# A change to a kernel

A Trainium2 kernel in raw Bass. Each change is traced through the code before it is run; then its result is given, and at the end why.

## The inputs

From the reference program:

~~~python
kernel_name = 'mk_prb_d1_jaxref_r4_88d2cc'
~~~

The reference program's inputs, by name, type and shape:

~~~text
L0_attn_x: float32 [16, 512, 256]
L0_attn_Wq: float32 [256, 256]
L0_attn_Wk: float32 [256, 256]
L0_attn_Wv: float32 [256, 256]
L0_attn_Wo: float32 [256, 256]
L0_attn_qn_w: float32 [16]
L0_attn_kn_w: float32 [16]
L0_ffn_centroids: float32 [8, 256]
L0_ffn_ln_g: float32 [256]
L0_ffn_ln_b: float32 [256]
L0_ffn_w1: float32 [8, 256, 1024]
L0_ffn_b1: float32 [8, 1024]
L0_ffn_w2: float32 [8, 1024, 256]
L0_ffn_b2: float32 [8, 256]
~~~

## The kernel

This version passes the check below. Parts that the changes do not touch are left out, as marked.

~~~python
import numpy as np
import concourse.bass as bass
from concourse import mybir
from contextlib import ExitStack
F32 = mybir.dt.float32
F32R = mybir.dt.float32r
BF16 = mybir.dt.bfloat16
I32 = mybir.dt.int32
U32 = mybir.dt.uint32
ALU = mybir.AluOpType
ACT = mybir.ActivationFunctionType
AX = mybir.AxisListType
B, N, D = 16, 512, 256
# ... lines 14 to 17 left out
P = 128
NT = T // P
CH = N // P
# ... lines 21 to 44 left out
XB = 3
# ... lines 46 to 81 left out
def scored(at):
    if at == 2 * (B - SCORE_FROM):
        return B - 1
    return SCORE_FROM + at // 2 if at in range(0, 2 * (B - 1 - SCORE_FROM), 2) else None
# ... lines 86 to 88 left out
def qk_at(nb, i):
    return PERIODS * (nb - 2) + 6 + i if i < 2 else PERIODS * (nb - 1) + i - 2
# ... lines 91 to 100 left out
def attention_and_routing(nc, a, out, k, ctx):
# ... lines 102 to 113 left out
    def sem(name):
        return ctx.enter_context(nc.semaphore(name))
# ... lines 116 to 130 left out
    xb = [sb(f"xb{i}", [P, CH, D]) for i in range(XB)]
    st = [sb(f"st{i}", [P, CH, 6]) for i in range(2)]
    mv = [sb(f"mv{i}", [P, CH, 2]) for i in range(2)]
    xshift = sb("xshift", [P, CH])
    veps = [sb(f"veps{i}", [P, CH]) for i in range(2)]
    rstd = [sb(f"rstd{i}", [P, CH]) for i in range(2)]
# ... lines 137 to 148 left out
    ssq = sb("ssq", [P, 64])
    lg = sb("lg", [P, 64])
    rs = [sb(f"rs{u}", [P, 64]) for u in range(2)]
    full = sb("full", [P, 2, N])
    hi = sb("hi", [P, 2, N], F32R)
    lo = sb("lo", [P, 2, N], F32R)
    stack = {n: [sb(f"st{n}{u}", [P, 4, N], F32R) for u in range(2)] for n in "qk"}
# ... lines 156 to 183 left out
    zero = sb("zero", [P, NT])
# ... lines 185 to 190 left out
    slot_div = sb("slot_div", [P, NT], I32)
    slot_p = sb("slot_p", [P, NT], BF16)
    slot_t = sb("slot_t", [P, NT], BF16)
    iota = sb("iota", [P, P])
    iota_h = sb("iota_h", [P, NT], BF16)
    S = [ps(f"S{i}", [P, 2, N]) for i in range(2)]
    pv = ps("pv", [P, N])
    W = [ps(f"W{i}", [P, N]) for i in range(2)]
    R = ps("R", [P, N])
    c_w = {n: sem(f"c_load_{n}") for n in "qkvo"}
# ... lines 201 to 208 stand in the diff
    s_proj, s_raw, s_sq, s_ssq, s_lg, s_rs, s_rk, s_rsq, s_rq, s_full, s_hi, s_lo = (
        sem(f"s_{n}") for n in ("proj", "raw", "sq", "ssq", "lg", "rs", "rk", "rsq", "rq", "full", "hi", "lo"))
    s_part = {(n, part): sem(f"s_part_{n}_{part}") for n in "qk" for part in ("hi", "lo")}
    s_stack = [sem(f"s_stack{u}") for u in range(2)]
    s_vp, s_v, s_qk, s_exp, s_pv, s_oT, s_rden, s_otok, s_on, s_onh, s_onl, s_wo, s_ao = (
        sem(f"s_{n}") for n in ("vp", "v", "qk", "exp", "pv", "oT", "rden", "otok", "on", "onh", "onl", "wo", "ao"))
    s_out = [sem(f"s_out{i}") for i in range(2)]
    g_mm, g_red, g_neg, g_turn, g_shf, g_shh, g_shl, g_out, g_in, g_zero = (
        sem(f"g_{n}") for n in ("mm", "red", "neg", "turn", "shf", "shh", "shl", "out", "in", "zero"))
    r_split, r_key, r_ge, r_pc, r_cnt, r_dg, r_best, r_ch, r_tie, r_sel, r_rank, r_place, r_last, r_iota, r_eq, r_hot, r_order, r_kept = (
        sem(f"r_{n}") for n in ("split", "key", "ge", "pc", "cnt", "dg", "best", "ch", "tie", "sel", "rank", "place", "last",
                                "iota", "eq", "hot", "order", "kept"))
    land = {n: xT[6 + i][:, 0, :].rearrange("p (d f) -> p d f", d=KD) for i, n in enumerate("qkvo")}
    offb = onf[:, 0:KD * P].rearrange("p (d f) -> p d f", d=KD)
    hot_p, hot_t = ([xT[8 + i // 2][:, i % 2, :].bitcast(BF16) if j == 0 else xT[6 + i // 2][:, i % 2, :].bitcast(BF16)
                     for i in range(HOT)] for j in range(2))
    hot_p, hot_t = ([h.rearrange("p (t q s) -> p t q s", t=COLS // 2, s=2) for h in hs] for hs in (hot_p, hot_t))
    hot_e = [xb[0][:, i, :].bitcast(BF16).rearrange("p (t q s) -> p t q s", t=COLS // 2, s=2) for i in range(2)]
    iota_r = xb[0][:, 2, 0:P].bitcast(BF16).rearrange("p (q s) -> p q s", s=2)
    word, part = (xb[2][:, 2, NT * i:NT * (i + 1)].bitcast(I32) for i in range(2))
    low = xb[2][:, 0:2, :].rearrange("p c d -> p (c d)").rearrange("p (e t) -> p e t", e=E)
    high_key, low_key = R[:, 5 * NT:6 * NT], R[:, 6 * NT:7 * NT]
    best, rank = R[:, NT - 1:NT], R[:, 7 * NT:8 * NT]
# ... lines 232 to 238 stand in the diff
        e.dma_start(xb[m % XB][:, :, :], x_batch[m]).then_inc(s_x[m % XB], 16)
    def load_first_x(e, half):
        at = slice(2 * half, 2 * half + 2)
        e.dma_start(xb[0][:, at, :], x_batch[0][:, at, :]).then_inc((s_x[0], c_x0)[half], 16)
    def put_part(e, nb, u, n, part):
        i = "qk".index(n)
        done = 2 * (2 * nb + u) + (1 if n == "k" else 2)
        e.wait_ge(s_hi if part == "hi" else s_lo, done)
        if nb and part == "hi" and n == "k":
            e.wait_ge(s_stack[u], 96 * nb)
        e.dma_start(parts_dram[u, i, ("hi", "lo").index(part)],
                    (hi if part == "hi" else lo)[:, i, :].bitcast(F32)).then_inc(s_part[n, part], 16)
    def put_parts(e, nb, u):
        for n in "kq":
            put_part(e, nb, u, n, "hi")
            put_part(e, nb, u, n, "lo")
    def stack_rows(e, u, n, part, r, pairs=slice(0, 4), done=None):
        src = parts_dram[u, "qk".index(n), part].rearrange("(p e) n -> e p n", e=2 * DH)
        e.dma_start(stack[n][u][r:P:4, pairs, :].bitcast(F32), src[:, pairs, :]).then_inc(done or s_stack[u], 16)
    def get_stack(e, nb, u):
        if nb:
            e.wait_ge(s_qk, HS * (nb - 1) + 16 * u + 16)
        elif u:
            e.wait_ge(c_blank, 1)
        half = 16 * (2 * nb + u + 1)
        e.wait_ge(s_part["k", "hi"], half)
        stack_rows(e, u, "k", 0, 0)
        stack_rows(e, u, "k", 0, 2)
        e.wait_ge(s_part["k", "lo"], half)
        stack_rows(e, u, "k", 1, 1)
        e.wait_ge(s_part["q", "hi"], half)
        stack_rows(e, u, "q", 0, 0)
# ... lines 271 to 292 stand in the diff
        put_part(e, 0, 0, "q", "lo")
        e.wait_ge(s_part["k", "hi"], 16)
        e.wait_ge(s_part["k", "lo"], 16)
        e.wait_ge(s_part["q", "hi"], 16)
        e.wait_ge(s_part["q", "lo"], 16)
        stack_rows(e, 0, "k", 0, 0, then)
        stack_rows(e, 0, "k", 0, 2, then)
        stack_rows(e, 0, "k", 1, 1, then)
        stack_rows(e, 0, "q", 0, 0, then)
        stack_rows(e, 0, "q", 0, 1, then)
        stack_rows(e, 0, "q", 1, 2, then)
    def shift_sync(e, n, u):
        at = [(i, h, 64 * h + 4 * i + 3) for i in range(2) for h in range(2)]
        src = [shift_dram[i].rearrange("(p e c) q -> e p (c q)", e=2, c=CH) for i in range(2)]
        e.dma_start(shift_dram.rearrange("i r (a b) -> (i r a) b", b=NT), zero[:, :]).then_inc(g_zero, 16)
        e.wait_ge(g_zero, 80 * n + 16)
        for i, h, row in at:
            e.dma_start(stack["q"][u][row:row + 1, :, :].bitcast(F32), src[i][h:h + 1]).then_inc(g_zero, 16)
# ... lines 311 to 315 left out
        for i, h, row in at:
            e.dma_start(stack["q"][u][row:row + 1, :, :].bitcast(F32), src[i][h:h + 1]).then_inc(g_in, 16)
        e.wait_ge(g_in, 64 * (n + 1))
    def sync_program(e, x):
# ... lines 320 to 326 left out
        for dst, src in ((tokens[:, :], a["tokens"]), (cand[:, :, :], a["cand"]), (iota[:, :], a["iota"])):
            e.dma_start(dst, src).then_inc(c_table, 16)
# ... lines 329 to 332 left out
        for b in range(B):
            nb = b + 1
            with e.If(needed > 0):
                shift_sync(e, 2 * b, 0)
            put_parts(e, b, 1)
            get_stack(e, b, 1)
            with e.If(needed > 0):
                shift_sync(e, 2 * b + 1, 1)
            if nb < B:
                put_parts(e, nb, 0)
                get_stack(e, nb, 0)
            if b == B - 2:
# ... lines 345 to 350 stand in the diff
            e.wait_ge(s_sT, m)
        to = S[m][:, d, :] if m < 2 else R[:, :]
        for c in range(CH):
            ins = e.transpose(to[:, c * P:(c + 1) * P], xb[m % XB][:, c, d * P:(d + 1) * P], k["ident"][:, :])
        ins.then_inc(s_turn, 1)
    def score_x(e, m):
        e.wait_ge(s_xT, 2 * m + 2)
        if m == 0:
            e.wait_ge(c_gain, 2)
        elif m == 1:
# ... lines 361 to 367 left out
    def project_qk(e, nb, i):
        u, n = i // 2, "qk"[i % 2]
        e.wait_ge(s_xl, 1 if nb == 0 else 2 * nb + 2)
        if i >= 2:
            e.wait_ge(s_raw, 4 * nb + turn_of(nb, i) - 1)
        elif nb >= 3:
            e.wait_ge(s_ao, 2 * (nb - 3) + i + 1)
        elif nb:
            e.wait_ge(s_v, 2 * (nb - 1) + turn_of(nb - 1, i) + 1)
        for j in range(6):
            d, (pw, px) = j // 3, PRODUCTS[j % 3]
            if nb == 0 and j == 3:
                e.wait_ge(s_xl, 2)
            ins = e.matmul(W[i % 2][:, :], w[n][pw][:, d, u * P:(u + 1) * P], (xh, xl)[px][nb % 2][:, d, :],
                           start=(j == 0), stop=(j == 5))
        ins.then_inc(s_proj, 1)
# ... lines 384 to 402 left out
        for c in range(2):
            at = (2 * i + c) * P
            for j in range(6):
                u, (px, pw) = j // 3, PRODUCTS[j % 3]
                ins = e.matmul(W[i][:, c * D:(c + 1) * D], (onh, onl)[px][:, u, at:at + P], w["o"][pw][:, u, :],
                               start=(j == 0), stop=(j == 5))
        ins.then_inc(s_wo, 1)
    def heads(e, b, hs):
        n = HS * b + hs
# ... lines 412 to 419 stand in the diff
        if n >= 2:
            e.wait_ge(s_exp, n - 1)
        for h in range(2):
            ins = e.matmul(S[n % 2][:, h, :], stack["k"][u][64 * h:64 * h + 64, p, c * P:(c + 1) * P],
                           stack["q"][u][64 * h:64 * h + 64, p, :], start=True, stop=True)
        ins.then_inc(s_qk, 1)
    def weigh(e, t):
        b, u, g, c = t // 16, t // 8 % 2, t // 4 % 2, t % 4
        e.wait_ge(s_exp, 2 * t + 2)
# ... lines 429 to 432 left out
        if t == 0:
            e.wait_ge(c_ocs, 1)
# ... lines 435 to 438 left out
    def shift_tensor(e, n, u):
        e.wait_ge(g_zero, 80 * (n + 1))
        for i in range(16):
# ... lines 442 to 444 left out
            for h in range(2):
                ins = e.matmul(S[i % 2][:, h, :], stack["q"][u][64 * h:64 * h + 64, p, c * P:(c + 1) * P],
                               stack["k"][u][64 * h:64 * h + 64, p, :], start=True, stop=True)
# ... lines 448 to 452 left out
    def route_tensor(e, ex, i):
# ... lines 454 to 463 left out
        elif i < STEPS:
# ... lines 465 to 477 left out
    def tensor_program(e, x):
# ... lines 479 to 481 left out
        for i in (1, 0, 3, 2):
            e.wait_ge(c_hi, 2 - i % 2)
            e.wait_ge(c_lo, 2 - i % 2)
            project_qk(e, 0, i)
# ... lines 486 to 491 left out
        project_v(e, 0, 0)
        score_x(e, 0)
        e.wait_ge(c_offb, 1)
        e.wait_ge(c_pv, 1)
        for d in range(KD):
            ins = e.matmul(pv[:, 0:E], offb[:, d, :], cent[:, d, :], start=(d == 0), stop=(d == KD - 1))
        ins.then_inc(c_oc, 1)
        e.wait_ge(c_below, 3)
        e.wait_ge(c_pool, 1)
# ... lines 501 to 508 stand in the diff
                at = PERIODS * b + kk
                if kk % 4 == 0:
# ... lines 511 to 525 stand in the diff
                    heads(e, b, 4 * kk + 1)
                    heads(e, b, 4 * kk + 2)
                if at:
                    weigh(e, 2 * at - 1)
                if scored(at - 3) is not None:
                    score_x(e, scored(at - 3))
                if at == PERIODS * B - 2:
                    x["turn"](e, 0, 0)
                    x["turn"](e, 0, 1)
                if not lean:
                    heads(e, b, 4 * kk + 2)
                heads(e, b, 4 * kk + 3)
                for m in (nb, nb + 1):
                    for i in range(4):
                        if m < B and qk_at(m, i) == at:
                            project_qk(e, m, i)
# ... lines 542 to 550 left out
                if scored(at - 1) is not None:
                    turn_x(e, scored(at - 1), 0)
                if scored(at - 2) is not None:
                    turn_x(e, scored(at - 2), 1)
# ... lines 555 to 577 left out
    def blank_stack(e):
        e.wait_ge(c_zero, 1)
        e.activation(stack["q"][1][:, :, :], zero[:, 0:1].unsqueeze(2).broadcast_to([P, 4, N]),
                     ACT.Copy).then_inc(c_blank, 1)
    def later_square(e, n):
        e.wait_ge(s_raw, 4 - n)
        e.wait_ge(c_ssq if n else s_ssq, 1)
        e.activation(sq[:, n, :], raw[1][:, n, :], ACT.Square).then_inc(s_sq, 1)
    def second_norm(e, cs):
        for c in cs:
            if c == 0:
                e.wait_ge(c_shift, 2)
                e.wait_ge(s_x[1], 16)
# ... lines 591 to 596 stand in the diff
            e.activation(xT[m][:, d, :], S[m][:, d, :], ACT.Copy).then_inc(s_xT, 1)
    def first_square(e, n):
        e.wait_ge(s_raw, 2 - n)
        e.activation(sq[:, n, :], raw[0][:, n, :], ACT.Square).then_inc(s_sq, 1)
    def first_inverse_rms(e, n):
        at = slice(32 * n, 32 * n + 32)
        summed, logs, done = (c_ssq, c_lg, c_rs) if n else (s_ssq, s_lg, s_rs)
        e.wait_ge(summed, 1)
        e.activation(lg[:, at], ssq[:, at], ACT.Ln, bias=eps_rms[:, 0:1], scale=1.0 / DH).then_inc(logs, 1)
        e.wait_ge(logs, 1)
        e.activation(rs[0][:, at], lg[:, at], ACT.Exp, scale=-0.5).then_inc(done, 1)
    def first_round(e, n):
        e.wait_ge(s_full, 2 - n)
        e.wait_ge(c_col, 1)
        e.activation(hi[:, n, :], full[:, n, :], ACT.Copy, scale=1.0 if n else wq_col[:, 0:1]).then_inc(s_hi, 1)
    def inverse_rms(e, nb, u):
        n = 2 * nb + u
        e.wait_ge(s_ssq, n + 1)
        if n:
            e.wait_ge(s_rs, n)
        e.activation(lg[:, :], ssq[:, :], ACT.Ln, bias=eps_rms[:, 0:1], scale=1.0 / DH).then_inc(s_lg, 1)
        e.wait_ge(s_lg, n + 1)
        if nb:
            e.wait_ge(s_rq, n - 1)
        e.activation(rs[u][:, :], lg[:, :], ACT.Exp, scale=-0.5).then_inc(s_rs, 1)
# ... lines 622 to 634 left out
    def scalar_program(e, x):
# ... lines 636 to 644 left out
        keep_first(e, 0)
        e.wait_ge(c_w["o"], 16)
        e.activation(w["o"][0][:, :, :], land["o"], ACT.Copy).then_inc(c_hi, 1)
        load_x(e, 3)
        first_square(e, 1)
        second_norm(e, (0, 1))
        first_inverse_rms(e, 1)
        second_norm(e, (2,))
        first_square(e, 0)
        second_norm(e, (3,))
        first_inverse_rms(e, 0)
        first_round(e, 1)
        round_first(e, 1)
# ... lines 658 to 669 stand in the diff
                at = PERIODS * b + kk
                if scored(at - 2) is not None:
                    evict_xT(e, scored(at - 2), 0)
                if scored(at - 3) is not None:
                    evict_xT(e, scored(at - 3), 1)
                    if scored(at - 3) + XB < B:
# ... lines 676 to 683 stand in the diff
                if at == 0:
                    load_x(e, 4)
# ... lines 686 to 691 stand in the diff
        x["first_gelus"](e)
        for i in range(2):
            evict_o(e, B - 1, i)
            put_out(e, B - 1, i)
    def moments(e, m):
# ... lines 697 to 702 stand in the diff
            ins = e.bn_stats(st[m % 2][:, c, :], xb[m % XB][:, c, :])
        ins.then_inc(s_bn, 1)
        e.wait_ge(s_bn, m + 1)
        for c in range(CH):
            ins = e.bn_aggr(mv[m % 2][:, c, :], st[m % 2][:, c, :])
        ins.then_inc(s_mv, 1)
        e.wait_ge(s_mv, m + 1)
        if m >= 2:
            e.wait_ge(s_rstd, m - 1)
# ... lines 712 to 718 stand in the diff
    def second_variance(e, m):
        i, n = m % 2, 3 * m
        if m >= 2:
            e.wait_ge(s_rstd2, m - 1)
        e.tensor_tensor(var2[i][:, :], rstd[i][:, :], rstd[i][:, :], ALU.mult).then_inc(s_v2, 1)
        e.wait_ge(s_v2, n + 1)
        e.tensor_tensor(var2[i][:, :], var2[i][:, :], mv[i][:, :, 1], ALU.mult).then_inc(s_v2, 1)
        e.wait_ge(s_v2, n + 2)
        e.tensor_scalar(var2[i][:, :], var2[i][:, :], LN_EPS, None, ALU.add).then_inc(s_v2, 1)
    def split_first(e, m):
        for d in range(KD):
            e.wait_ge(c_xh[m], d + 1)
            e.tensor_tensor(xl[m][:, d, :], S[m][:, d, :], xh[m][:, d, :].bitcast(F32), ALU.subtract).then_inc(s_xl, 1)
# ... lines 732 to 734 left out
    def first_sums(e, n):
        e.wait_ge(s_sq, 2 - n)
        e.tensor_reduce(ssq[:, 32 * n:32 * n + 32], sq[:, n, :].rearrange("p (r d) -> p r d", d=DH), AX.X,
                        ALU.add).then_inc(c_ssq if n else s_ssq, 1)
    def first_rest(e, n):
        e.wait_ge(s_hi, 2 - n)
        e.scalar_tensor_tensor(lo[:, n, :], full[:, n, :], 1.0 if n else wq_col[:, 0:1], hi[:, n, :].bitcast(F32),
                               ALU.mult, ALU.subtract).then_inc(s_lo, 1)
    def keep_score(e, m):
        e.wait_ge(s_sc, m + 1)
        if m:
            e.wait_ge(s_sm, m)
        e.transpose(sT[:, :, :].rearrange("p c e -> p (c e)"), R[:, 0:P]).then_inc(s_sT, 1)
        e.wait_ge(s_sT, m + 1)
        e.wait_ge(s_rstd2, m + 1)
        if m:
            e.wait_ge(s_score, m)
        e.tensor_tensor(sm[:, :, :], sT[:, :, 0:E], rstd2[m % 2][:, :].unsqueeze(2).broadcast_to([P, CH, E]),
                        ALU.mult).then_inc(s_sm, 1)
        e.wait_ge(s_sm, m + 1)
        e.tensor_tensor(scores[:, :, CH * m:CH * (m + 1)].rearrange("p e c -> p c e"), sm[:, :, :],
                        oc[:, :].unsqueeze(1).broadcast_to([P, CH, E]), ALU.add).then_inc(s_score, 1)
    def turn_raw(e, nb, i):
        u, n = i // 2, i % 2
        e.wait_ge(s_proj, 4 * nb + turn_of(nb, i) + 1)
        if nb:
            e.wait_ge(s_full, 2 * (2 * (nb - 1) + u) + 2)
        e.transpose(raw[u][:, n, :], W[n][:, :]).then_inc(s_raw, 1)
    def sum_squares(e, nb, u):
        n = 2 * nb + u
        e.wait_ge(s_sq, 2 * n + 2)
        if n:
            e.wait_ge(s_lg, n)
        e.tensor_reduce(ssq[:, :], sq[:, :, :].rearrange("p n (r d) -> p (n r) d", d=DH), AX.X, ALU.add).then_inc(s_ssq, 1)
    def turn_back(e, nb, u, n):
        done = 2 * nb + u
        if n == "k":
            e.wait_ge(s_rk, done + 1)
        else:
            e.wait_ge(s_rq, done + 1)
        if done:
            e.wait_ge(s_lo, 2 * (done - 1) + (1 if n == "k" else 2))
        i = "qk".index(n)
        e.transpose(full[:, i, :], raw[u][:, i, :]).then_inc(s_full, 1)
# ... lines 779 to 798 left out
    def shift_vector(e, n):
# ... lines 800 to 804 left out
        e.tensor_scalar(mx[:, :, :, :], mx[:, :, :, :], -1.0, None, ALU.mult).then_inc(g_neg, 1)
# ... lines 806 to 811 left out
    def split_scores(e, ex, j):
        bits, words, parts = word, scores[:, ex, :].bitcast(I32), part
# ... lines 814 to 819 left out
        elif j == 1:
            e.wait_ge(r_split, 6 * ex + 1)
            e.tensor_tensor(bits, bits, words, ALU.bitwise_xor).then_inc(r_split, 1)
        elif j == 2:
            e.wait_ge(r_split, 6 * ex + 2)
            e.tensor_scalar(parts, bits, LOW_BITS, None, ALU.arith_shift_right).then_inc(r_split, 1)
        elif j == 3:
            e.wait_ge(r_split, 6 * ex + 3)
            e.tensor_scalar(scores[:, ex, :], parts, UNIT, None, ALU.mult).then_inc(r_split, 1)
# ... lines 829 to 832 left out
    def ask(e, ex, i):
        n = STEPS * ex + i
        if i == 0:
# ... lines 836 to 838 left out
            e.scalar_tensor_tensor(high_key, taken[:, :], TAKEN, scores[:, ex, :], ALU.mult, ALU.add).then_inc(r_key, 1)
            e.memset(best[:, :], START).then_inc(r_key, 1)
            e.wait_ge(r_key, 4 * ex + 2)
        elif i == HIGH_STEPS:
# ... lines 843 to 854 left out
    def answer(e, ex, i):
# ... lines 856 to 859 left out
        e.scalar_tensor_tensor(best[:, :], digit[:, :], STEP[i], best[:, :], ALU.mult, ALU.add).then_inc(r_best, 1)
# ... lines 861 to 867 left out
    def choose_ties(e, ex):
        e.wait_ge(r_tie, ex + 1)
        e.tensor_scalar(need[:, :], R[:, 0:1], -1.0, float(C), ALU.mult, ALU.add).then_inc(r_place, 1)
        e.tensor_tensor_scan(csum[:, 1:1 + NT], R[:, 2 * NT:3 * NT], zero[:, :], 0.0, ALU.add, ALU.add).then_inc(r_place, 1)
# ... lines 872 to 874 left out
        e.scalar_tensor_tensor(tie[:, :], rank[:, :], need[:, 0:1], eq[:, :], ALU.is_lt, ALU.mult).then_inc(r_place, 1)
# ... lines 876 to 879 left out
    def place(e, ex):
# ... lines 881 to 885 left out
        e.tensor_tensor_scan(csum[:, 1:1 + NT], R[:, 2 * NT:3 * NT], zero[:, :], 0.0, ALU.add, ALU.add).then_inc(r_place, 1)
# ... lines 887 to 889 left out
        e.scalar_tensor_tensor(rank[:, :], rank[:, :], float(C * ex), sel[:, :], ALU.add, ALU.mult).then_inc(r_place, 1)
        e.wait_ge(r_place, n + 3)
        e.tensor_tensor(slot[:, :], slot[:, :], rank[:, :], ALU.add).then_inc(r_place, 1)
    def rest(e):
        e.wait_ge(r_sel, 2 * (E - 1))
        e.tensor_scalar(sel_last[:, :], taken[:, :], -1.0, 1.0, ALU.mult, ALU.add).then_inc(r_last, 1)
    def place_rest(e):
        e.wait_ge(r_rank, E)
        e.wait_ge(r_place, 8 * (E - 1))
        e.tensor_tensor_scan(csum[:, 1:1 + NT], R[:, 4 * NT:5 * NT], zero[:, :], 0.0, ALU.add, ALU.add).then_inc(r_last, 1)
# ... lines 900 to 902 left out
        e.scalar_tensor_tensor(rank_last[:, :], rank_last[:, :], float(C * (E - 1)), sel_last[:, :], ALU.add, ALU.mult).then_inc(r_last, 1)
# ... lines 904 to 912 left out
    def order_columns(e, i):
# ... lines 914 to 927 left out
        e.tensor_scalar(hot_t[i % HOT][:, :, 0:NT, :], hot_e[i % 2], tokens[:, 0:1], None, ALU.mult)
        e.tensor_tensor(hot_t[i % HOT][:, :, NT:2 * NT, :], hot_e[i % 2], pair(iota_h, NT), ALU.mult).then_inc(r_hot, 1)
    def keep_order(e):
# ... lines 931 to 933 left out
        e.scalar_tensor_tensor(k["order_rows"][:, :], R[:, NT:2 * NT], float(P), slot[:, :], ALU.mult, ALU.add).then_inc(r_kept, 1)
    def vector_program(e, x):
        e.memset(stack["q"][0][:, :, :].bitcast(F32), 0.0).then_inc(c_dve, 1)
# ... lines 937 to 939 left out
        e.memset(zero[:, :], 0.0).then_inc(c_zero, 1)
        e.memset(centg[:, :, :], 0.0).then_inc(c_gain, 1)
        moments(e, 0)
# ... lines 943 to 946 left out
        e.scalar_tensor_tensor(wq_row[:, :], qk_row[:, 0, :], SCALE, qk_row[:, 1, :], ALU.mult, ALU.mult).then_inc(c_wq, 1)
        e.scalar_tensor_tensor(wq_col[:, :], qk_col[:, 0:1], SCALE, qk_col[:, 1:2], ALU.mult, ALU.mult).then_inc(c_col, 1)
        e.wait_ge(c_gain, 1)
        e.tensor_tensor(centg[:, :, 0:E], cent[:, :, :], k["gain"][:, :].unsqueeze(2).broadcast_to([P, KD, E]),
                        ALU.mult).then_inc(c_gain, 1)
# ... lines 952 to 954 left out
        e.wait_ge(c_flag, 1)
        e.tensor_scalar(flag[:, :], flag_f[:, :], SAFE_BOUND / DH, None, ALU.is_gt).then_inc(c_flag, 1)
        split_first(e, 0)
        moments(e, 1)
        turn_raw(e, 0, 1)
        split_weights(e, "v")
        first_sums(e, 1)
        turn_raw(e, 0, 0)
        second_variance(e, 0)
# ... lines 964 to 983 stand in the diff
            nb = b + 1
            for kk in range(PERIODS):
                at = PERIODS * b + kk
                if kk % 4 == 0:
# ... lines 988 to 997 stand in the diff
                    e.wait_ge(c_table, 16 * TABLES)
                    e.memset(taken, 0.0)
                    for j in range(5):
                        split_scores(e, 0, j)
                if ex is not None and i == 0 and ex:
                    choose_ties(e, ex - 1)
                if ex is not None and i == 1 and ex:
                    place(e, ex - 1)
                if ex is not None and ex < E - 1:
                    if i:
                        answer(e, ex, i - 1)
                    if i < STEPS:
                        ask(e, ex, i)
                    else:
                        choose(e, ex)
                if ex == E - 1 and i == 0:
                    rest(e)
                if ex == E - 1 and i == 1:
                    place_rest(e)
                for m in (nb, nb + 1):
                    for i in range(4):
                        if m < B and qk_at(m, i) + 1 == at and at:
                            turn_raw(e, m, i)
                if scored(at) is not None and at:
                    moments(e, scored(at))
                if scored(at - 1) is not None:
                    norm_x(e, scored(at - 1))
# ... lines 1025 to 1033 stand in the diff
                if b and kk == 1:
                    turn_o(e, b - 1, 1)
                if kk == 5:
                    turn_o(e, b, 0)
                if b and kk == 0:
                    denominators(e, b - 1, 3)
                if kk in (2, 4, 6):
                    denominators(e, b, kk // 2 - 1)
                for u in range(2):
                    if nb < B and back_at(nb, u) == at:
                        turn_back(e, nb, u, "k")
                        turn_back(e, nb, u, "q")
# ... lines 1046 to 1064 left out
                if nb == B and kk == 6:
                    for d in range(KD):
                        x["first_affine"](e, d)
                    for d in range(KD):
                        x["split_n"](e, 0, d)
                if nb == B and kk == 7:
                    x["first_scale"](e, 1)
        denominators(e, B - 1, 3)
        turn_o(e, B - 1, 1)
    def first_power(e, m):
# ... lines 1075 to 1085 stand in the diff
        if m >= 2:
            e.wait_ge(s_sm, m - 1)
        e.tensor_tensor(rstd2[m % 2][:, :], var2[m % 2][:, :], k["half"][:, 0:CH], ALU.pow).then_inc(s_rstd2, 1)
    def split_x(e, nb):
        src, i = xT[nb % XRING], nb % 2
        e.wait_ge(s_xT, 2 * nb + 2)
        if nb >= 2:
            e.wait_ge(s_vp, 2 * (nb - 1))
        e.tensor_copy(xh[i][:, :, :], src[:, :, :]).then_inc(s_xh, 1)
        e.wait_ge(s_xh, nb - 1)
        for d in range(KD):
            e.tensor_tensor(xl[i][:, d, :], src[:, d, :], xh[i][:, d, :].bitcast(F32), ALU.subtract).then_inc(s_xl, 1)
    def square(e, nb, i):
# ... lines 1099 to 1102 left out
        e.tensor_tensor(sq[:, n, :], raw[u][:, n, :], raw[u][:, n, :], ALU.mult).then_inc(s_sq, 1)
    def scale_qk(e, nb, u):
        n = 2 * nb + u
        q, kk = (raw[u][:, i, :].rearrange("p (r d) -> p r d", d=DH) for i in range(2))
        e.wait_ge(s_rs, n + 1)
        e.tensor_tensor(kk, kk, rs[u][:, 32:64].unsqueeze(2).broadcast_to([P, 32, DH]), ALU.mult).then_inc(s_rk, 1)
        e.tensor_tensor(q, q, rs[u][:, 0:32].unsqueeze(2).broadcast_to([P, 32, DH]), ALU.mult).then_inc(s_rsq, 1)
        e.wait_ge(s_rsq, n)
        e.tensor_tensor(q, q, wq_row[:, :].unsqueeze(1).broadcast_to([P, 32, DH]), ALU.mult).then_inc(s_rq, 1)
    def first_scale_qk(e):
        q, kk = (raw[0][:, i, :].rearrange("p (r d) -> p r d", d=DH) for i in range(2))
        e.wait_ge(c_rs, 1)
        e.tensor_tensor(kk, kk, rs[0][:, 32:64].unsqueeze(2).broadcast_to([P, 32, DH]), ALU.mult).then_inc(s_rk, 1)
        e.wait_ge(s_rs, 1)
        e.tensor_tensor(q, q, rs[0][:, 0:32].unsqueeze(2).broadcast_to([P, 32, DH]), ALU.mult).then_inc(s_rq, 1)
    def split_qk(e, nb, u):
        half = 2 * nb + u
        for i, n in ((1, "k"), (0, "q")):
            done = 2 * half + 2 - i
            e.wait_ge(s_full, done)
# ... lines 1123 to 1129 stand in the diff
                e.wait_ge(s_part[n, "lo"], 16 * half)
            e.tensor_tensor(lo[:, i, :], full[:, i, :], hi[:, i, :].bitcast(F32), ALU.subtract).then_inc(s_lo, 1)
    def divide(e, b, q):
        n, g = 4 * b + q, q % 2
        e.wait_ge(s_rden, n + 1)
        if n >= 2:
            e.wait_ge(s_on, n // 2)
        e.tensor_tensor(otok[:, :, DH * g:DH * (g + 1)], oT[n % 2][:, :, 0:DH],
                        rden[n % 2][:, :].unsqueeze(2).broadcast_to([P, 16, DH]), ALU.mult).then_inc(s_otok, 1)
    def split_o(e, b, u):
# ... lines 1140 to 1146 left out
    def gpsimd_program(e, x):
        e.memset(k["eps_ln"][:, :], LN_EPS)
        e.memset(k["half"][:, :], -0.5).then_inc(c_below, 1)
        for i in range(2):
            e.memset(v[i][:, :, :, :], 1.0)
            ins = e.memset(stack["k"][i][:, :, :].bitcast(F32), 1.0)
        ins.then_inc(c_pool, 1)
        e.wait_ge(c_below, 1)
        first_power(e, 0)
        e.wait_ge(s_xn, 1)
        e.memset(below[:, :], 1.0).then_inc(c_below, 1)
        e.wait_ge(c_below, 2)
# ... lines 1159 to 1184 stand in the diff
                for u in range(2):
                    if nb < B and squares_at(nb, u) + 1 == at:
                        scale_qk(e, nb, u)
                if nb < B and (back_at(nb, 0) + 1 == at):
                    split_qk(e, nb, 0)
                if nb == B and kk == 2:
                    for c in range(CH):
                        x["gather"](e, 0, c)
                if kk in (2, 4, 6):
# ... lines 1194 to 1203 left out
                if nb < B and back_at(nb, 1) == at:
                    split_qk(e, nb, 1)
# ... lines 1206 to 1210 left out
    tiles = dict(xT=xT, xb=xb, xh=xh, xl=xl, stack=stack, prob=prob, sq=sq, full=full, hi=hi, lo=lo,
# ... lines 1212 to 1220 left out
def experts(nc, a, out, k, ctx, t):
    U = 2
# ... lines 1223 to 1225 left out
    G = 4
    def sb(name, shape, dt=F32):
        return ctx.enter_context(nc.sbuf_tensor(name, shape, dt))
    def sem(name):
        return ctx.enter_context(nc.semaphore(name))
# ... lines 1231 to 1238 left out
    g = [flat(t["xb"][1]), flat(t["xb"][2]), flat(t["xT"][8]), flat(t["xT"][9])]
# ... lines 1240 to 1242 left out
    nT = [t["nT"], [t["hi"], t["lo"]]]
    act = [flat(x) for x in t["act"]]
    hid = [[[t["stack"][n][u][:, j, :] for n in "kq" for j in range(4)] for u in range(2)],
# ... lines 1246 to 1251 left out
    mv = [sb(f"e_mv{u}", [P, CH, 2]) for u in range(G)]
# ... lines 1253 to 1257 left out
    xshift = [sb(f"e_xs{u}", [P, CH]) for u in range(G)]
# ... lines 1259 to 1264 left out
    f_const, f_one = sem("f_const"), sem("f_one")
    f_w1, f_w2, f_w1h, f_w1l, f_w2h, f_w2l = (sem(f"f_{n}") for n in ("w1", "w2", "w1h", "w1l", "w2h", "w2l"))
    f_b2 = [sem(f"f_b2{i}") for i in range(2)]
    f_g = [sem(f"f_g{u}") for u in range(G)]
    f_bn, f_mv, f_std, f_zs, f_zv, f_turn, f_nf, f_nh, f_nl, f_base = (
        sem(f"f_{n}") for n in ("bn", "mv", "std", "zs", "zv", "turn", "nf", "nh", "nl", "base"))
    f_up, f_act, f_hh, f_hv, f_hl, f_dn, f_y = (sem(f"f_{n}") for n in ("up", "act", "hh", "hv", "hl", "dn", "y"))
    f_rest = sem("f_rest")
    f_out = [sem(f"f_out{u}") for u in range(2)]
# ... lines 1274 to 1323 left out
    def layer_up(e, n, fc):
# ... lines 1325 to 1330 left out
        elif j % 2 == 0:
# ... lines 1332 to 1337 left out
    def layer_down(e, n, c, fc):
        if fc == 0 and CH * n + c >= 2:
            e.wait_ge(f_y, CH * n + c - 1)
        elif fc == 0 and c == 0:
# ... lines 1342 to 1350 left out
        ins = e.matmul(down[c % 2][:, 0:D], hid[n % 2][1][fc][:, tokens], both[:, 0:D], start=False, stop=(fc == NFC - 1),
                       skip_group_check=True)
# ... lines 1353 to 1382 left out
    def scale_scalar(e, n):
# ... lines 1384 to 1387 left out
        for c in range(2):
            ins = e.activation(z[:, c, :], g[u][:, c, :], ACT.Identity, bias=zshift[u][:, c:c + 1], scale=inv[u][:, 1, c:c + 1])
        ins.then_inc(f_zs, 1)
    def affine(e, n, d):
# ... lines 1392 to 1394 left out
        e.activation(nf[:, d, :], turned(n, d)[:, :], ACT.Identity, bias=k["offset"][:, d:d + 1],
                     scale=k["gain"][:, d:d + 1]).then_inc(f_nf, 1)
    def gelu(e, n, fc):
# ... lines 1398 to 1401 left out
        e.activation(act[fc % UP], up[fc % UP], ACT.Gelu_apprx_tanh,
                     bias=b1[:, n // U, fc:fc + 1]).then_inc(f_act, 1)
        if fc % 2:
# ... lines 1405 to 1407 left out
            elif n:
# ... lines 1409 to 1438 left out
    def moments(e, n, c):
        if c == 0:
            e.wait_ge(f_g[n % G], 16 * CH * (n // G + 1))
            if n:
                e.wait_ge(f_mv, n)
        ins = e.bn_stats(st[:, c, :], g[n % G][:, c, :])
        if c == CH - 1:
            ins.then_inc(f_bn, 1)
    def aggregate(e, n):
# ... lines 1448 to 1450 left out
        for c in range(CH):
            ins = e.bn_aggr(mv[n % G][:, c, :], st[:, c, :])
        ins.then_inc(f_mv, 1)
    def first_scale(e, n):
# ... lines 1455 to 1457 left out
        for c in range(CH):
            ins = e.tensor_scalar(z[:, c, :], g[n][:, c, :], mv[n][:, c, 0:1], inv[n][:, 1, c:c + 1], ALU.subtract, ALU.mult)
# ... lines 1460 to 1462 left out
    def first_affine(e, d):
# ... lines 1464 to 1466 left out
        e.tensor_scalar(nf[:, d, :], turned(0, d)[:, :], k["gain"][:, d:d + 1], k["offset"][:, d:d + 1],
                        ALU.mult, ALU.add).then_inc(f_nf, 1)
# ... lines 1469 to 1474 left out
    def scale_vector(e, n):
# ... lines 1476 to 1479 left out
        for c in range(2, CH):
            ins = e.tensor_scalar(z[:, c, :], g[u][:, c, :], mv[u][:, c, 0:1], inv[u][:, 1, c:c + 1], ALU.subtract, ALU.mult)
        ins.then_inc(f_zv, 1)
    def add_x(e, n):
# ... lines 1484 to 1488 left out
        for c in range(CH):
            e.scalar_tensor_tensor(g[u][:, c, :], g[u][:, c, :], xscale[u][:, c:c + 1], b2[ex % 2],
                                   ALU.mult, ALU.add).then_inc(f_base, 1)
    def split_n(e, n, d):
# ... lines 1493 to 1496 left out
        elif n:
            for part in t["s_part"].values():
                e.wait_ge(part, 32 * B)
# ... lines 1500 to 1502 left out
    def split_hid(e, n, fc):
# ... lines 1504 to 1506 left out
        else:
# ... lines 1508 to 1510 left out
            elif n:
# ... lines 1512 to 1515 left out
    def finish(e, n, c):
# ... lines 1517 to 1522 left out
        e.scalar_tensor_tensor(y[u][:, c, :], down[c % 2][:, D:2 * D], xshift[n % G][:, c:c + 1], g[n % G][:, c, :],
# ... lines 1524 to 1526 left out
    def first_moments(e, n):
        for c in range(CH):
            moments(e, n, c)
        aggregate(e, n)
    def vector_program(e):
# ... lines 1532 to 1539 left out
        for n in range(UNITS):
            ex = n // U
            for fc in range(NFC):
# ... lines 1543 to 1546 left out
                if n and n + 2 < UNITS and 1 <= fc <= CH:
                    moments(e, n + 2, fc - 1)
# ... lines 1549 to 1564 left out
    def gather(e, n, c):
# ... lines 1566 to 1568 left out
        elif n == 0:
# ... lines 1570 to 1581 left out
    def scales(e, n):
# ... lines 1583 to 1592 left out
        e.tensor_tensor(va[u][:, 0, :], mv[u][:, :, 1], k["eps_ln"][:, :], ALU.add).then_inc(f_std, 1)
        e.wait_ge(f_std, i + 1)
        e.tensor_tensor(va[u][:, 1, :], va[u][:, 0, :], k["eps_ln"][:, :], ALU.mult).then_inc(f_std, 1)
        e.wait_ge(f_std, i + 2)
        e.tensor_tensor(va[u][:, 1, :], va[u][:, 1, :], mv[u][:, :, 1], ALU.add).then_inc(f_std, 1)
# ... lines 1598 to 1600 left out
        e.tensor_tensor(nm[u][:, :], mv[u][:, :, 0], minus[:, :], ALU.mult).then_inc(f_std, 1)
        e.wait_ge(f_std, i + 5)
        e.tensor_tensor(zshift[u][:, :], nm[u][:, :], inv[u][:, 1, :], ALU.mult).then_inc(f_std, 1)
        e.tensor_tensor(xscale[u][:, :], inv[u][:, 0, :], one[:, :], ALU.add)
        e.tensor_tensor(xshift[u][:, :], nm[u][:, :], inv[u][:, 0, :], ALU.mult).then_inc(f_std, 1)
# ... lines 1606 to 1619 left out
def kernel(**inputs):
# ... lines 1621 to 1626 left out
    arrays = {
# ... lines 1628 to 1631 left out
        "qk_row": np.broadcast_to(np.stack([i["L0_attn_qn_w"], i["L0_attn_kn_w"]])[None], (P, 2, DH)),
        "qk_col": np.tile(np.stack([i["L0_attn_qn_w"], i["L0_attn_kn_w"]], 1), (P // DH, 1)),
# ... lines 1634 to 1654 left out
~~~

## The check

Each version is built for the chip and then run in the instruction-level simulator with its race detector on. The run must end, and the outputs must be finite and agree with the reference within bounds. A version can fail by a data race, a semaphore race, a deadlock, NaN or inf, wrong values, a read of memory that it has not written, or a refusal by the build. The simulator fills memory that was never written with NaN and refuses most reads of bytes that still belong to an earlier tile.

## Change 1, to the kernel above

~~~diff
--- before.py
+++ after.py
@@ -201,8 +201,9 @@
     c_const, c_hi, c_lo, c_wq, c_flag, c_gain, c_offb, c_oc, c_ocs, c_dve, c_pool, c_below, c_pv = (
         sem(f"c_{n}") for n in ("const", "hi", "lo", "wq", "flag", "gain", "offb", "oc", "ocs", "dve", "pool", "below", "pv"))
     c_xh = [sem(f"c_xh{m}") for m in range(2)]
-    c_x0, c_ssq, c_lg, c_rs, c_col, c_stack, c_table, c_zero, c_blank, c_shift = (
-        sem(f"c_{n}") for n in ("x0", "ssq", "lg", "rs", "col", "stack", "table", "zero", "blank", "shift"))
+    c_x0, c_ssq, c_lg, c_rs, c_col, c_table, c_zero, c_blank, c_shift, s_xs = (
+        sem(f"c_{n}") for n in ("x0", "ssq", "lg", "rs", "col", "table", "zero", "blank", "shift", "xs"))
+    c_stack = [sem(f"c_stack{p}") for p in range(2)]
     s_x = [sem(f"s_x{i}") for i in range(XB)]
     s_bn, s_mv, s_ve, s_rstd, s_v2, s_rstd2, s_xn, s_turn, s_xT, s_sc, s_sT, s_sm, s_score, s_xh, s_xl = (
         sem(f"s_{n}") for n in ("bn", "mv", "ve", "rstd", "v2", "rstd2", "xn", "turn", "xT", "sc", "sT", "sm", "score", "xh", "xl"))
@@ -232,7 +233,8 @@
     tie, taken = R[:, 3 * NT:4 * NT], R[:, 4 * NT:5 * NT]
     CONSTS = 6
     TABLES = 3
-    FIRST_ROWS = 12
+    FIRST_ROWS = 6
+    SHARED = range(2, 6)
     def load_x(e, m):
         if m >= XB:
             e.wait_ge(s_turn, 2 * (m - XB) + 2)
@@ -271,22 +273,25 @@
         stack_rows(e, u, "q", 0, 1)
         e.wait_ge(s_part["q", "lo"], half)
         stack_rows(e, u, "q", 1, 2)
-    def first_rows(e, n, part, r):
+    def first_row(e, n, part, r, p):
         i = "qk".index(n)
-        for p in range(2):
-            e.dma_start(stack[n][0][r:P:4, p, :].bitcast(F32),
-                        (hi if part == "hi" else lo)[32 * p:32 * p + 32, i, :].bitcast(F32)).then_inc(c_stack, 16)
+        e.dma_start(stack[n][0][r:P:4, p, :].bitcast(F32),
+                    (hi if part == "hi" else lo)[32 * p:32 * p + 32, i, :].bitcast(F32)).then_inc(c_stack[p], 16)
     def first_stack(e):
         then = slice(2, 4)
         e.wait_ge(c_pool, 1)
         e.wait_ge(s_hi, 1)
-        first_rows(e, "k", "hi", 0)
-        first_rows(e, "k", "hi", 2)
+        first_row(e, "k", "hi", 0, 0)
+        first_row(e, "k", "hi", 2, 0)
+        first_row(e, "k", "hi", 0, 1)
         e.wait_ge(s_lo, 1)
-        first_rows(e, "k", "lo", 1)
+        first_row(e, "k", "lo", 1, 0)
         e.wait_ge(c_dve, 1)
         e.wait_ge(s_lo, 2)
-        first_rows(e, "q", "lo", 2)
+        first_row(e, "q", "lo", 2, 0)
+        first_row(e, "k", "hi", 2, 1)
+        first_row(e, "k", "lo", 1, 1)
+        first_row(e, "q", "lo", 2, 1)
         put_part(e, 0, 0, "k", "hi")
         put_part(e, 0, 0, "k", "lo")
         put_part(e, 0, 0, "q", "hi")
@@ -345,6 +350,8 @@
                 x["load_first"](e)
     def turn_x(e, m, d):
         e.wait_ge(s_xn, m + 1)
+        if m in SHARED:
+            e.wait_ge(s_xs, m - 1)
         if m >= 2 and d:
             e.wait_ge(s_xT, 2 * m + 1)
         elif m >= 2:
@@ -412,8 +419,9 @@
         u, g, c, i = hs // 16, hs // 8 % 2, hs // 2 % 4, hs % 2
         p = 2 * g + i
         if n == 0:
-            e.wait_ge(c_stack, 16 * FIRST_ROWS)
+            e.wait_ge(c_stack[0], 16 * FIRST_ROWS)
         elif n == 1:
+            e.wait_ge(c_stack[1], 16 * FIRST_ROWS)
             e.wait_ge(s_xT, 4)
         elif hs % 16 == 0 or n == 8:
             e.wait_ge(s_stack[u], 96 * (b + 1))
@@ -501,8 +509,6 @@
         e.wait_ge(c_dve, 1)
         e.wait_ge(c_flag, 2)
         needed = e.value_load(flag[0:1, 0:1], min_val=0, max_val=1)
-        project_qk(e, 1, 0)
-        project_qk(e, 1, 1)
         for b in range(B):
             nb = b + 1
             for kk in range(PERIODS):
@@ -511,15 +517,20 @@
                     with e.If(needed > 0):
                         u = kk // 4
                         e.wait_ge(s_stack[u], 96 * (b + 1))
-                        e.wait_ge(c_stack, 16 * FIRST_ROWS)
+                        for landed in c_stack:
+                            e.wait_ge(landed, 16 * FIRST_ROWS)
                         e.wait_ge(s_xT, 4)
                         if b or u:
                             e.wait_ge(s_exp, 4 * at)
                         shift_tensor(e, 2 * b + u, u)
                 lean = at >= PERIODS * (B - 1) - 2 and at not in (PERIODS * (B - 1) + 4, PERIODS * (B - 1) + 5)
                 heads(e, b, 4 * kk)
+                if at == 0:
+                    project_qk(e, 1, 0)
                 if not lean:
                     heads(e, b, 4 * kk + 1)
+                if at == 0:
+                    project_qk(e, 1, 1)
                 if at:
                     weigh(e, 2 * at - 2)
                 if lean:
@@ -591,6 +602,13 @@
             ins = e.activation(xb[1][:, c, :], xb[1][:, c, :], ACT.Identity, bias=xshift[:, c:c + 1], scale=rstd[1][:, c:c + 1])
         if c == CH - 1:
             ins.then_inc(s_xn, 1)
+    def later_norm(e, m, c):
+        e.wait_ge(c_shift, 2 * m)
+        e.wait_ge(s_x[m % XB], 16 * (m // XB + 1))
+        ins = e.activation(xb[m % XB][:, c, :], xb[m % XB][:, c, :], ACT.Identity, bias=xshift[:, c:c + 1],
+                           scale=rstd[m % 2][:, c:c + 1])
+        if c == CH - 1:
+            ins.then_inc(s_xs, 1)
     def keep_first(e, m):
         for d in range(KD):
             e.wait_ge(s_xl, 2 * m + d + 1)
@@ -658,12 +676,11 @@
         first_round(e, 0)
         e.wait_ge(c_dve, 1)
         e.wait_ge(s_hi, 2)
-        first_rows(e, "q", "hi", 0)
-        first_rows(e, "q", "hi", 1)
+        for p in range(2):
+            first_row(e, "q", "hi", 0, p)
+            first_row(e, "q", "hi", 1, p)
+        keep_first(e, 1)
         later_square(e, 1)
-        later_square(e, 0)
-        keep_first(e, 1)
-        inverse_rms(e, 0, 1)
         for b in range(B):
             nb = b + 1
             for kk in range(PERIODS):
@@ -676,8 +693,14 @@
                         load_x(e, scored(at - 3) + XB)
                 if b and kk in (5, 6):
                     evict_o(e, b - 1, kk - 5)
+                if scored(at - 1) in SHARED:
+                    later_norm(e, scored(at - 1), 2)
                 softmax(e, 4 * at)
+                if at == 0:
+                    later_square(e, 0)
                 softmax(e, 4 * at + 1)
+                if scored(at - 1) in SHARED:
+                    later_norm(e, scored(at - 1), 3)
                 for u in range(2):
                     if nb < B and squares_at(nb, u) + 1 == at:
                         inverse_rms(e, nb, u)
@@ -686,6 +709,8 @@
                 if b and kk == 5:
                     put_out(e, b - 1, 0)
                 softmax(e, 4 * at + 2)
+                if at == 0:
+                    inverse_rms(e, 0, 1)
                 softmax(e, 4 * at + 3)
                 if b and kk == 6:
                     put_out(e, b - 1, 1)
@@ -697,6 +722,8 @@
         e.wait_ge(s_x[m % XB], 16 * (m // XB + 1))
         if m >= 2:
             e.wait_ge(s_mv, m - 1)
+        if m - 2 in SHARED or m == 3:
+            e.wait_ge(c_shift, 2 * (m - 2))
         for c in range(CH):
             if m == 0 and c == 2:
                 e.wait_ge(c_x0, 16)
@@ -712,7 +739,7 @@
         e.tensor_scalar(veps[m % 2][:, :], mv[m % 2][:, :, 1], LN_EPS, None, ALU.add).then_inc(s_ve, 1)
     def norm_x(e, m):
         e.wait_ge(s_rstd, m + 1)
-        for c in range(CH):
+        for c in range(2 if m in SHARED else CH):
             ins = e.tensor_scalar(xb[m % XB][:, c, :], xb[m % XB][:, c, :], mv[m % 2][:, c, 0:1], rstd[m % 2][:, c:c + 1],
                                   ALU.subtract, ALU.mult)
         ins.then_inc(s_xn, 1)
@@ -964,20 +991,16 @@
         first_sums(e, 0)
         turn_back(e, 0, 0, "k")
         turn_raw(e, 0, 3)
+        first_rest(e, 1)
+        turn_back(e, 0, 0, "q")
         turn_raw(e, 0, 2)
-        turn_back(e, 0, 0, "q")
-        first_rest(e, 1)
         first_rest(e, 0)
+        split_first(e, 1)
         copy_v(e, 0, 1)
         copy_v(e, 0, 0)
-        split_first(e, 1)
-        sum_squares(e, 0, 1)
-        turn_raw(e, 1, 0)
         e.wait_ge(c_oc, 1)
         e.tensor_copy(oc[:, :], pv[:, 0:E]).then_inc(c_ocs, 1)
         second_variance(e, 1)
-        e.wait_ge(c_ocs, 1)
-        keep_score(e, 0)
         e.wait_ge(c_flag, 2)
         needed = e.value_load(flag[0:1, 0:1], min_val=0, max_val=1)
         for b in range(B):
@@ -988,10 +1011,12 @@
                     with e.If(needed > 0):
                         shift_vector(e, 2 * b + kk // 4)
                 if at == 0:
+                    e.wait_ge(c_ocs, 1)
+                    keep_score(e, 0)
+                    turn_raw(e, 1, 0)
+                    sum_squares(e, 0, 1)
+                    moments(e, 2)
                     turn_raw(e, 1, 1)
-                    turn_back(e, 0, 1, "k")
-                    moments(e, 2)
-                    turn_back(e, 0, 1, "q")
                     keep_score(e, 1)
                 ex, i = routed(at)
                 if at == ROUTE:
@@ -1025,9 +1050,13 @@
                     second_variance(e, scored(at - 1))
                 if scored(at - 3) is not None:
                     keep_score(e, scored(at - 3))
+                if at == 1:
+                    turn_back(e, 0, 1, "k")
                 for u in range(2):
                     if nb < B and squares_at(nb, u) == at:
                         sum_squares(e, nb, u)
+                if at == 1:
+                    turn_back(e, 0, 1, "q")
                 for i in range(2):
                     if nb < B and v_at(nb, i) + 1 == at:
                         copy_v(e, nb, i)
@@ -1075,11 +1104,17 @@
         e.wait_ge(s_ve, m + 1)
         if m >= 2:
             e.wait_ge(s_v2, 3 * (m - 1))
+        if m - 2 in SHARED:
+            e.wait_ge(s_xs, m - 3)
         e.tensor_tensor(rstd[m % 2][:, :], veps[m % 2][:, :], k["half"][:, 0:CH], ALU.pow).then_inc(s_rstd, 1)
-    def second_shift(e):
-        e.wait_ge(s_rstd, 2)
-        e.tensor_tensor(xshift[:, :], mv[1][:, :, 0], rstd[1][:, :], ALU.mult).then_inc(c_shift, 1)
-        e.wait_ge(c_shift, 1)
+    def shift_x(e, m):
+        e.wait_ge(s_rstd, m + 1)
+        if m == 2:
+            e.wait_ge(s_xn, 2)
+        elif m > 2:
+            e.wait_ge(s_xs, m - 2)
+        e.tensor_tensor(xshift[:, :], mv[m % 2][:, :, 0], rstd[m % 2][:, :], ALU.mult).then_inc(c_shift, 1)
+        e.wait_ge(c_shift, 2 * m - 1)
         e.tensor_scalar(xshift[:, :], xshift[:, :], -1.0, None, ALU.mult).then_inc(c_shift, 1)
     def second_power(e, m):
         e.wait_ge(s_v2, 3 * m + 3)
@@ -1123,7 +1158,8 @@
             if half:
                 e.wait_ge(s_part[n, "hi"], 16 * half)
             if half == 1 and n == "k":
-                e.wait_ge(c_stack, 16 * FIRST_ROWS)
+                for landed in c_stack:
+                    e.wait_ge(landed, 16 * FIRST_ROWS)
             e.tensor_copy(hi[:, i, :], full[:, i, :]).then_inc(s_hi, 1)
             e.wait_ge(s_hi, done)
             if half:
@@ -1159,26 +1195,30 @@
         e.affine_select(out=below[:, :], in_=below[:, :], compare_op=ALU.is_ge, fill=0.0,
                         base=-1, pattern=[[1, P]], channel_multiplier=-1).then_inc(c_below, 1)
         first_power(e, 1)
-        second_shift(e)
+        shift_x(e, 1)
         first_scale_qk(e)
         second_power(e, 0)
-        scale_qk(e, 0, 1)
         second_power(e, 1)
         square(e, 1, 0)
         first_power(e, 2)
-        split_qk(e, 0, 1)
+        shift_x(e, 2)
+        scale_qk(e, 0, 1)
         for b in range(B):
             nb = b + 1
             for kk in range(PERIODS):
                 at = PERIODS * b + kk
                 if scored(at) is not None and at:
                     first_power(e, scored(at))
+                    if scored(at) in SHARED:
+                        shift_x(e, scored(at))
                 if scored(at - 1) is not None:
                     second_power(e, scored(at - 1))
                 for m in (nb, nb + 1):
                     for i in range(4):
                         if m < B and qk_at(m, i) + 1 == at:
                             square(e, m, i)
+                if at == 0:
+                    split_qk(e, 0, 1)
                 if b and kk == 0:
                     divide(e, b - 1, 3)
                     split_o(e, b - 1, 0)
~~~

### Trace

1. Hunks in order.
- Semaphores: `c_stack` becomes a list of two, `s_xs` is new. `FIRST_ROWS` goes from 12 to 6, and `SHARED = range(2, 6)` is new.
- `first_row` sends one pair per call and raises `c_stack[p]`. `first_stack` is reordered.
- `turn_x` waits on `s_xs`. `heads` waits on `c_stack[0]` at n = 0 and on `c_stack[1]` at n = 1.
- Tensor: `project_qk(1, 0)` and `(1, 1)` move from before the loop to between the heads of `at == 0`. The shift branch waits on both semaphores.
- Scalar: new `later_norm` (xb, xshift, rstd), reordered first rows, `keep_first(1)` earlier, `later_square(0)` and `inverse_rms(0, 1)` moved into `at == 0`.
- Vector: a `c_shift` wait in `moments`, `norm_x` over 2 chunks for SHARED, a reordered preamble, `keep_score(0)`, `turn_raw(1, 0)` and `sum_squares(0, 1)` moved into `at == 0`, and `turn_back(0, 1, ...)` moved from `at == 0` to `at == 1`.
- GpSimd: a wait in `first_power`, `shift_x` generalised from `second_shift`, a two-semaphore wait in `split_qk`, `scale_qk(0, 1)` later, and `split_qk(0, 1)` inside `at == 0`.

2. Semaphore names and counts. Ten names unpack from ten strings, "xs" among them. Do the new thresholds add up? For p = 0, `first_stack` sends k hi 0, k hi 2, k lo 1 and q lo 2, and scalar sends q hi 0 and q hi 1: six DMAs, 96. For p = 1 the same six are sent. `16 * FIRST_ROWS` = 96, so each wait takes the full count. The Trainium skill's DMA page says that only the full increment means landed data, and 96 is the full total of six.

3. Heads and pairs. n = 0 has p = 0 and n = 1 has p = 1; n = 2 to 7 alternate between them, and n = 8 waits on `s_stack`. S[0] at n = 0: is its earlier reader done? `keep_first(0)` is issued on scalar before the q hi rows, which follow `e.wait_ge(s_hi, 2)`, and those rows are part of the 96. S[1] is covered by `e.wait_ge(s_xT, 4)`. Both close.

4. `SHARED` handshake. `first_power(2)` runs before the loop and `moments(2)` at `at == 0`, so scored(0) = 2, scored(2) = 3, scored(4) = 4 and scored(6) = 5. `later_norm` runs at `at` = 1, 3, 5, 7 and leaves `s_xs` = 1, 2, 3, 4. `turn_x(m)` waits for m - 1, which matches. `c_shift` reaches 4 after `shift_x(2)`, and `later_norm(2)` waits for 4. `shift_x(3)` rewrites xshift after `s_xs` >= 1, and `shift_x(2)` after `s_xn` >= 2, the end of `second_norm`. `first_power(4)` rewrites rstd[0] after `s_xs` >= 1. `moments(4)` rewrites mv[0] after `c_shift` >= 4, and `moments(3)` rewrites mv[1] after 2. For m = 5, `turn_x` waits for 4, the last value. The in-place write of xb by scalar follows `c_shift`, hence `s_rstd`, hence the statistics read of that tile. These close.

5. `at == 0`, the new dependencies. Vector `sum_squares(0, 1)` waits for `s_sq` >= 4; the fourth increment is `later_square(0)` after softmax(0), which needs only heads(0). `turn_raw(1, 0)` waits for `project_qk(1, 0)`, issued after heads(0), and for `s_full` >= 2 * (2 * 0 + 0) + 2 = 2, met before the loop. `inverse_rms(0, 1)` after softmax(2) needs `s_ssq` >= 2, which vector gives. No cycle here. `square(1, 0)` now precedes `scale_qk(0, 1)` on GpSimd and writes sq[:, 0, :], which `sum_squares(0, 1)` reads; the waits inside `square` are left out, so that point stays open.

6. GpSimd into the loop. `first_power(2)` needs `moments(2)` of `at == 0`. `scale_qk(0, 1)` needs `s_rs` >= 2. At `at == 0` comes `square(1, 1)` (qk_at(1, 1) = 8 * (-1) + 7 = -1 with PERIODS 8, and -1 + 1 = 0; the eight follows from the kk values), then `split_qk(0, 1)`, which waits for `s_full` >= 3. That count must come from vector's `turn_back(0, 1, "k")`.

7. Vector at `at == 1`. Does anything ahead of the moved `turn_back` need it? The printed order in the period is: routing, then `if m < B and qk_at(m, i) + 1 == at and at: turn_raw(e, m, i)`, then `moments`, `norm_x`, `second_variance`, `keep_score`, and only then the new `if at == 1: turn_back(e, 0, 1, "k")`.
- At b = 0, nb = 1, m = 1, i = 2: `qk_at` takes its second branch, PERIODS * (1 - 1) + 2 - 2 = 0, and 0 + 1 == 1. So `turn_raw(1, 2)` is issued at `at == 1`.
- There u = 1, and `e.wait_ge(s_full, 2 * (2 * (nb - 1) + u) + 2)` is a wait for 2 * 1 + 2 = 4. It guards raw[1] until both halves of (0, 1) have been turned back.

8. Who raises `s_full` to 4? The printed increment is in `turn_back`. Before the loop, (0, 0, "k") and (0, 0, "q") give 2. The third and fourth are (0, 1, "k") and (0, 1, "q"), now both later in the same vector stream than the wait. VectorE's queue is strict FIFO by the Trainium skill's PSUM page, so nothing passes the waiting instruction. In the old code both stood under `at == 0`, ahead of `turn_raw(1, 2)`, and the wait was met.

9. Could the other caller supply the counts, `back_at(nb, u) == at` for nb = 1 in period 0? `turn_back(1, 0, "k")` has done = 2 and waits for `s_lo` >= 3. `s_lo` is 2 after the first rests, and the next increment is from `split_qk(0, 1)`, which waits for `s_full` >= 3. So that caller would be stuck too. The count cannot get past 2.

10. Spread of the stop. `split_qk(0, 1)` stays blocked on GpSimd, the second half of the stack is never written, and tensor stops at the latest at the heads that wait on `s_stack[1]`. `project_qk(1, 3)`, with turn 3, waits for `s_raw` >= 4 + 3 - 1 = 6, which `turn_raw(1, 1)` gives, so the stop does not begin there; it begins on vector.

11. Weighing. The split normalisation and the two stack semaphores hold in the printed lines. The unseen waits of `square` leave one access open, but nothing printed makes a fault of it. The certain fault, on every schedule, is vector waiting for `s_full` >= 4 in `turn_raw(1, 2)` ahead of its own two increments. The forecast is a deadlock in the second period.

Verdict before the run: it deadlocks (chance of passing: 4 in 100).

### Result

The version deadlocked.

~~~text
DeadlockException: Deadlock detected!
simulate(): machine quiescent with 12 timeline(s) still parked — deadlock:
  Core 0: DVE waits for an instruction of its own.
  The program has branches, so an instruction said to be still to come may never run.
  Core 0: DVE is stuck at I-13757 (StreamTranspose, kernel.py:789): s_full (Sem158) is 2 and must be >= 4. DVE I-13769 (StreamTranspose, kernel.py:805) would add 1, but comes 7 instructions after this wait, on the same engine; 61 more instructions would add to it.
  Core 0: PL is stuck at I-19023 (EventSemaphore, just before kernel.py:1163): s_full (Sem158) is 2 and must be >= 3. DVE I-13769 (StreamTranspose, kernel.py:805) would add 1, but comes 7 instructions after I-13757, where DVE is stuck; 61 more instructions would add to it.
  Core 0: SP is stuck at I-127 (DMACopy, kernel.py:251): s_hi (Sem159) is 2 and must be >= 3. PL I-19025 (Ten
~~~

## Trying a fix

Steps 7 and 8 found this fault: DVE stands in `turn_raw(1, 2)` with `s_full` (Sem158) 2 and needing 4, while its own `turn_back(0, 1, ...)` comes later. PL needs 3. The message is cut in the SP line. Both calls must precede that period's `turn_raw` loop.

~~~diff
--- before.py
+++ after.py
@@ -1040,4 +1040,7 @@
                 if ex == E - 1 and i == 1:
                     place_rest(e)
+                if at == 1:
+                    turn_back(e, 0, 1, "k")
+                    turn_back(e, 0, 1, "q")
                 for m in (nb, nb + 1):
                     for i in range(4):
@@ -1051,11 +1054,7 @@
                 if scored(at - 3) is not None:
                     keep_score(e, scored(at - 3))
-                if at == 1:
-                    turn_back(e, 0, 1, "k")
                 for u in range(2):
                     if nb < B and squares_at(nb, u) == at:
                         sum_squares(e, nb, u)
-                if at == 1:
-                    turn_back(e, 0, 1, "q")
                 for i in range(2):
                     if nb < B and v_at(nb, i) + 1 == at:
~~~

The two calls bring `s_full` to 4 ahead of the wait. They need `s_rk` and `s_rq` at 2, from `scale_qk(0, 1)`, and PL already stands behind that call; their `s_lo` counts of 1 and 2 come before the loop. `split_qk(0, 1)` can then release SP and the second stack. No count changes. The remaining risk is a race that the deadlock hid, most likely at the left-out waits of `square`. Chance of passing: 77 in 100.

The patched version passed the check.

The run confirms that both calls ahead of `turn_raw(1, 2)` let the program end with right values; a chip did not run it. The patch cures the fault and adds no wait, but gives up the later slot: `norm_x(2)` and `second_variance(2)` now queue behind both turns.

## Why change 1 failed

The deciding rule is the code's own wait in `turn_raw`, which guards `raw[1]`, together with the Trainium skill's strict FIFO for VectorE: an engine cannot pass a wait to reach the increments that would meet it. In the passing kernel both turns stood under `at == 0`, ahead of the wait. A chip would hang too, by the same wait and FIFO; not run.

The trace in hindsight. The forecast was right, and steps 7 and 8 decided it. Step 10 is borne out for GpSimd. The result settles step 9: the other caller did not supply the count.

Step 6 inferred PERIODS as 8, its definition being left out. The doubt in steps 5 and 11, `square(1, 0)` against the read of `sq` in `sum_squares(0, 1)`, rests on left-out waits. The message does not touch it. The patched version leaves those calls where the change put them and passes with the race detector on, so no race showed there.

To carry over. When calls that raise a semaphore are moved later on one in-order engine, evaluate every wait on that engine between the old and new places that needs those increments, directly or through another engine, loop-generated calls included.
